# A change to a kernel

A Trainium2 kernel in raw Bass. Each change is traced through the code before it is run; then its result is given, and at the end why.

## The inputs

The reference program's inputs, by name, type and shape:

~~~text
L0_attn_x: float32 [8, 512, 256]
L0_attn_Wq: float32 [256, 256]
L0_attn_bq: float32 [256]
L0_attn_Wk: float32 [256, 256]
L0_attn_bk: float32 [256]
L0_attn_Wv: float32 [256, 256]
L0_attn_bv: float32 [256]
L0_attn_Wo: float32 [256, 256]
L0_attn_bo: float32 [256]
L0_attn_R: float32 [16, 16]
L0_ffn_wg: float32 [256, 8]
L0_ffn_w1: float32 [8, 256, 1024]
L0_ffn_b1: float32 [8, 1024]
L0_ffn_w2: float32 [8, 1024, 256]
L0_ffn_b2: float32 [8, 256]
~~~

## The kernel

This version passes the check below. Parts that the changes do not touch are left out, as marked.

~~~python
from contextlib import ExitStack
import concourse.bass as bass
from concourse import mybir
F32 = mybir.dt.float32
BF16 = mybir.dt.bfloat16
F16 = mybir.dt.float16
I32 = mybir.dt.int32
ALU = mybir.AluOpType
ACT = mybir.ActivationFunctionType
AX = mybir.AxisListType
P = 128
HEAD_DIM = 16
EPS_LN = 1e-5
EPS_Z = 1e-8
# ... lines 15 to 18 left out
def macaron_kernel(nc, x, Wq, bq, Wk, bk, Wv, bv, Wo, bo, R, wg, w1, b1, w2, b2, out):
    NBAT, SEQ, D = x.shape
    E, _, F = w1.shape
    T = NBAT * SEQ
    KD = D // P
    NJ = SEQ // P
    FM = F // P
    CAP = int(CAPACITY_FACTOR * T / E)
    NS = CAP // P
    HALF = CAP // 2
    SLOTS = E * CAP
    ROW = D + EXTRA
    QSCALE = 1.0 / float(HEAD_DIM) ** 0.5
    GT, ID, SHIFT, RSTD = D + C_GATE, D + C_ID, D + C_SHIFT, D + C_RSTD
# ... lines 33 to 37 left out
    with ExitStack() as ctx:
        def sb(name, shape, dt=F32):
            return ctx.enter_context(nc.sbuf_tensor(name, shape, dt))
        def sem(name):
            return ctx.enter_context(nc.semaphore(name))
# ... lines 43 to 45 left out
        ones = sb("ones", [P, P])
        ones_b = sb("ones_b", [P, P], BF16)
# ... lines 48 to 54 stand in the diff
        ids = sb("ids", [P, T // P])
        exponent = sb("exponent", [P, NJ])
        eps = sb("eps", [P, NJ])
        filler = sb("filler", [P, 1, ROW])
        w_raw = sb("w_raw", [P, 4, KD, D])
# ... lines 60 to 130 left out
        kf = in_spare(2 * KD, KD)
        o_tok = in_spare(3 * KD, KD).rearrange("p k t -> p (k t)")
# ... lines 133 to 139 left out
            return spare_rows[:, block * NJ * D:(block + 1) * NJ * D]
        qf = [in_rows(i).rearrange("p (k t) -> p k t", k=KD) for i in range(2)]
# ... lines 142 to 154 stand in the diff
        s_zero = sem("s_zero")
        s_rzero = sem("s_rzero")
# ... lines 157 to 168 left out
        s_x2 = sem("s_x2")
# ... lines 170 to 179 left out
        s_rxlo = sem("s_rxlo")
        s_rlg = sem("s_rlg")
        s_rtop = sem("s_rtop")
        s_req = sem("s_req")
        s_rdl = sem("s_rdl")
# ... lines 185 to 194 left out
        s_rpm = sem("s_rpm")
# ... lines 196 to 233 left out
        s_qkps = sem("s_qkps")
        s_qk = sem("s_qk")
        s_qk2 = sem("s_qk2")
        s_vps = sem("s_vps")
# ... lines 238 to 244 stand in the diff
        s_kt = sem("s_kt")
        s_kvps = sem("s_kvps")
        s_kv = sem("s_kv")
        s_ops = sem("s_ops")
        s_o = sem("s_o")
        s_otp = sem("s_otp")
        s_ohi = sem("s_ohi")
        s_olo = sem("s_olo")
        s_yps = sem("s_yps")
# ... lines 254 to 259 stand in the diff
        ALL_SLOTS = 16 * NS * E // 2
        def steps(eng, first, loop_from, loop_to, last, body):
            for n in range(first, loop_from):
                body(n, n // 2, n)
            with eng.Fori(0, (loop_to - loop_from) // 2) as i:
                for u in range(2):
                    body(loop_from + u + 2 * i, (loop_from + u) // 2 + i, loop_from + u)
            for n in range(loop_to, last):
                body(n, n // 2, n)
# ... lines 269 to 275 left out
            return xT_first if r < NBAT and r % 2 == 0 else [r_xT_hi[:, :, :], r_xT_lo[:, :, :]]
        def route_bank(r):
# ... lines 278 to 283 stand in the diff
            def load_rows(n):
                sp.dma_start(rows_first[:, n, :, 0:D],
                             x_rows[n * SEQ:(n + 1) * SEQ, :].rearrange("(j p) d -> p j d", p=P)
                             ).then_inc(s_rx[n], 16)
            def fill(ph):
                sp.dma_start(routed[ph].rearrange("(n p) d -> p n d", p=P),
                             filler[:, :, :].to_broadcast([P, SLOTS // P, ROW])).then_inc(s_fill[ph], 16)
# ... lines 291 to 333 left out
            for hd in range(P // HEAD_DIM):
                at = slice(hd * HEAD_DIM, (hd + 1) * HEAD_DIM)
# ... lines 336 to 362 left out
            steps(sp, 2, 2, NBAT, NBAT, attention_traffic)
# ... lines 364 to 369 left out
            steps(sp, E + 2, E + 2, 2 * E, 2 * E, load_both)
# ... lines 371 to 375 left out
        def _(pool):
            pool.memset(filler[:, :, :], 0.0).then_inc(s_const, 1)
            pool.memset(ident[:, :], 0.0).then_inc(s_const, 1)
            pool.memset(ones[:, :], 1.0).then_inc(s_const, 1)
            pool.memset(ones_b[:, :], 1.0).then_inc(s_const, 1)
            pool.memset(exponent[:, :], -0.5).then_inc(s_const, 1)
            pool.memset(eps[:, :], EPS_LN).then_inc(s_const, 1)
            pool.iota(rank_i[:, :], pattern=[[-1, E]], base=E, channel_multiplier=0).then_inc(s_const, 1)
            pool.iota(ids_i[:, :], pattern=[[P, T // P]], base=0, channel_multiplier=1).then_inc(s_const, 1)
            pool.wait_ge(s_const, 8)
            pool.memset(filler[:, :, ID:ID + 1], FAR).then_inc(s_const, 1)
            pool.affine_select(out=ident[:, :], in_=ident[:, :], compare_op=ALU.not_equal, fill=1.0,
# ... lines 388 to 394 stand in the diff
            pool.tensor_copy(ids[:, :], ids_i[:, :]).then_inc(s_const, 1)
            assert N_CONST == 13
            pool.wait_ge(s_const, N_CONST)
            pool.tensor_copy(rank[:, :], rank_i[:, :]).then_inc(s_const, 1)
            pool.affine_select(out=same_head[:, :], in_=minus_half_head[:, :], compare_op=ALU.is_ge, fill=0.0,
# ... lines 400 to 407 stand in the diff
                pool.wait_ge(s_rvar, n + 1)
                pool.tensor_tensor(at, at, eps[:, :, None], ALU.add).then_inc(s_rve, 1)
                pool.wait_ge(s_rve, n + 1)
                pool.tensor_tensor(route_rows(r)[:, :, RSTD:RSTD + 1], at, exponent[:, :, None],
                                   ALU.pow).then_inc(s_rrs, 1)
            def route_scatter(n, h, r):
                ph = r // NBAT
                pool.wait_ge(s_fill[ph], 16)
                pool.wait_ge(s_ridx, n + 1)
                pool.wait_ge(s_rgate, n + 1)
                if r >= NBAT:
                    pool.wait_ge(s_rid, n - NBAT + 1)
                else:
                    pool.wait_ge(s_rid_first, 1)
                pool.wait_ge(s_rsh, n + 1)
                pool.sem_inc(s_scatter_go, 1)
                for j in range(NJ):
                    landed = s_rscat_first if ph == 0 else s_rscat[r % 2]
                    pool.indirect_dma_start(routed[ph], bass.IndirectOffsetOnAxis(ap=route_idx(r)[:, j:j + 1], axis=0),
                                            route_rows(r)[:, j, :], None, bounds_check=SLOTS - 1,
                                            oob_is_err=False).then_inc(landed, 16)
            for n in range(NBAT):
                route_rstd(n, n // 2, n)
            for n in range(NBAT):
                route_scatter(n, n // 2, n)
            def w2_high(n, h, r):
# ... lines 434 to 437 left out
                for i in range(2):
                    nc.gpsimd.tensor_scalar(w2_hi[:, i * FM // 2:(i + 1) * FM // 2, :],
                                            w2_sb[r % 2][:, i * FM // 2:(i + 1) * FM // 2, :],
                                            W_SCALE, None, ALU.mult).then_inc(s_w2hi, 1)
# ... lines 442 to 455 left out
            steps(pool, 0, 0, E - 2, E, slots_out)
            def add_bo(n, h, r):
                pool.wait_ge(s_ax[r % 2], 16 * (h + 1))
                if r >= 2:
                    pool.wait_ge(s_x2, n - 1)
                pool.tensor_tensor(xb[r % 2][:, :, :], x1[r % 2][:, :, :],
                                   bo_sb[:, :, :].to_broadcast([P, NJ, D]), ALU.add).then_inc(s_xb, 1)
            def norm_rstd(n, h, r):
                at = a_mv[:, :, 1:2]
                pool.wait_ge(s_avar, n + 1)
                pool.tensor_tensor(at, at, eps[:, :, None], ALU.add).then_inc(s_ave, 1)
                pool.wait_ge(s_ave, n + 1)
                if r >= 1:
                    pool.wait_ge(s_axn, n)
# ... lines 470 to 486 stand in the diff
            steps(pool, E, E, 2 * E - 2, 2 * E, slots_out)
        @block.scalar
        def _(act):
            for i in range(4):
                act.wait_ge(s_wT_pe, i + 1)
                nc.scalar.activation(wT_hi[:, i, :, :].rearrange("p k d -> p (k d)"), ps[:, i, :], ACT.Copy,
                                     scale=W_SCALE).then_inc(s_wT, 1)
            act.wait_ge(s_wT_pe, 5)
            nc.scalar.mul(b1_cols[:, :], ps[:, 4, 0:E * FM], H_SCALE).then_inc(s_wT, 1)
            nc.scalar.mul(qk_bias[:, :], ps[:, 4, E * FM:E * FM + 2 * KD], QSCALE).then_inc(s_wT, 1)
            def route_norm(n, h, r):
                at = route_rows(r)
# ... lines 499 to 503 left out
                for j in range(NJ):
                    ins = nc.scalar.activation(route_xn(r)[:, j, :], at[:, j, 0:D], ACT.Identity,
                                               scale=at[:, j, RSTD:RSTD + 1], bias=at[:, j, SHIFT:SHIFT + 1])
                ins.then_inc(s_rxn, 1)
# ... lines 508 to 514 left out
            def route_exp(n, h, r):
                act.wait_ge(s_rdl, n + 1)
                if r >= 1:
                    act.wait_ge(s_rsum, n)
                nc.scalar.activation(r_ex[:, :, :], r_dl[:, :, :], ACT.Exp,
                                     scale=1.0 / W_SCALE).then_inc(s_rex, 1)
# ... lines 521 to 544 left out
            def relu(n, h, r):
                if r >= 1:
                    act.wait_ge(s_y, NS * n)
                for m in range(FM):
# ... lines 549 to 552 left out
                    for dst, done in ((hT_hi[:, m, :], s_hhi), (h_full[:, m % 2, :], s_hf)):
                        nc.scalar.activation(dst.rearrange("p (a t) -> p a t", a=2), ps[:, b:b + 2, 0:HALF],
# ... lines 555 to 564 left out
            steps(act, 0, 2, E - 2, E, expert)
            def norm(n, h, r):
# ... lines 567 to 569 left out
                for j in range(NJ):
                    ins = nc.scalar.activation(a_xn[:, j, :], x1[r % 2][:, j, :], ACT.Identity,
# ... lines 572 to 583 stand in the diff
                        act.wait_ge(s_yps, n - 1)
                    nc.scalar.copy(oT_hi, feat_banks(0)).then_inc(s_ohi, 1)
                if early:
                    for c in range(2 * KD):
                        act.wait_ge(s_qk, 2 * KD * n + c + 1)
                        if c == 0 and r >= 1:
                            act.wait_ge(s_fps, 2 * KD * n)
                        nc.scalar.activation(qk2[:, c, :], qk[:, c, :], ACT.Square).then_inc(s_qk2, 1)
# ... lines 592 to 617 stand in the diff
        @block.tensor
        def _(pe):
            pe.wait_ge(s_const, N_CONST)
            pe.wait_ge(s_wload, 16 * 7)
            for i in range(4):
                for k in range(KD):
                    for m in range(KD):
                        mm = nc.tensor.transpose(ps[:, i, k * D + m * P:k * D + (m + 1) * P],
                                                 w_raw[:, i, m, k * P:(k + 1) * P], ident[:, :])
                mm.then_inc(s_wT_pe, 1)
            nb = E * FM + 2 * KD
            nc.tensor.transpose(ps[:, 4, 0:nb], bias_rows[:, :], ident[0:nb, 0:nb]).then_inc(s_wT_pe, 1)
# ... lines 630 to 632 left out
            def product(dst, pairs):
                for i, (stationary, moving) in enumerate(pairs):
                    mm = nc.tensor.matmul(dst, stationary, moving, start=(i == 0), stop=(i == len(pairs) - 1))
                return mm
            def rows_T(n, h, r):
                b = route_bank(r)
                pe.wait_ge(s_rxn, n + 1)
                if r > NBAT:
                    pe.wait_ge(s_rxlo, n)
                elif 2 <= r < NBAT:
                    pe.wait_ge(s_rxlo, n - 1)
                for j in range(NJ):
                    for k in range(KD):
                        mm = nc.tensor.transpose(ps[:, b + k, j * P:(j + 1) * P],
                                                 route_xn(r)[:, j, k * P:(k + 1) * P], ident[:, :])
                mm.then_inc(s_rtp, 1)
            def logits(n, h, r):
                pe.wait_ge(s_rxlo, n + 1)
                if r >= 1:
                    pe.wait_ge(s_rdl, n)
# ... lines 653 to 659 stand in the diff
            def counts(n, h, r):
                pe.wait_ge(s_roh, n + 1)
                if r % NBAT == 0:
                    pe.wait_ge(s_zero, r // NBAT + 1)
                else:
                    pe.wait_ge(s_rseen, n - r // NBAT)
# ... lines 666 to 672 stand in the diff
                for back in range(1, NJ):
                    mm = nc.tensor.matmul(dst[:, back:NJ, :], ones_b[:, :], oh[:, 0:NJ - back, :],
                                          start=False, stop=(back == NJ - 1))
                mm.then_inc(s_rcnt, 1)
            rows_T(0, 0, 0)
            for n in range(NBAT + 1):
                if n + 1 < NBAT:
                    rows_T(n + 1, (n + 1) // 2, n + 1)
                if n < NBAT:
                    logits(n, n // 2, n)
                if n >= 1:
                    counts(n - 1, (n - 1) // 2, n - 1)
            def slots_T(n, h, r):
                pe.wait_ge(s_xs, n + 1)
                for c in range((NS + 1) // 2):
                    if c == 2 and r % E:
                        pe.wait_ge(s_hf, FM * n - 1)
                    for s in range(2 * c, min(2 * c + 2, NS)):
                        for k in range(KD):
                            at = k * 2 * P + (s - 2 * c) * P
                            mm = nc.tensor.transpose(ps[:, T_BANKS[c], at:at + P],
                                                     xs[:, s, k * P:(k + 1) * P], ident[:, :])
                    mm.then_inc(s_xtp, 1)
            def hidden(n, h, r):
                pe.wait_ge(s_xlo, 3 * n + 3)
                pe.wait_ge(s_w1lo, KD * (n + 1))
                for m in range(FM):
# ... lines 700 to 703 left out
                    for k in range(KD):
                        for i, (w_part, x_part) in enumerate(parts):
                            for a in range(2):
                                mm = nc.tensor.matmul(ps[:, b + a, 0:HALF], w_part[:, k, m * P:(m + 1) * P],
                                                      x_part[:, k, a * HALF:(a + 1) * HALF],
                                                      start=(k == 0 and i == 0), stop=(k == KD - 1 and i == 2))
                    mm.then_inc(s_h, 1)
            def expert_out(n, h, r):
                pe.wait_ge(s_hhi, FM * (n + 1))
                pe.wait_ge(s_w2lo, 2 * (n + 1))
                for s in range(NS):
# ... lines 715 to 717 left out
                    for w_part in (w2_hi, w2_lo):
                        for m in range(FM):
                            nc.tensor.matmul(ps[:, b, 0:D], hT_hi[:, m, s * P:(s + 1) * P], w_part[:, m, :],
# ... lines 721 to 723 left out
                    for m in range(FM):
                        mm = nc.tensor.matmul(ps[:, b, 0:D], hT_lo[:, m, s * P:(s + 1) * P], w2_hi[:, m, :],
                                              start=False, stop=(m == FM - 1))
                    mm.then_inc(s_y, 1)
# ... lines 728 to 730 left out
                    slots_T(n + 1, h, r + 1)
                expert_out(n, h, r)
# ... lines 733 to 744 stand in the diff
                        for k in range(KD):
                            mm = nc.tensor.transpose(ps[:, k, j * P:(j + 1) * P],
                                                     a_xn[:, j, k * P:(k + 1) * P], ident[:, :])
                    mm.then_inc(s_atp, 1)
# ... lines 749 to 779 stand in the diff
                                ).then_inc(s_qkps, 1)
                if late:
                    pe.wait_ge(s_o, b + 1)
                    for j in range(NJ):
                        for k in range(KD):
                            mm = nc.tensor.transpose(ps[:, k, j * P:(j + 1) * P],
# ... lines 786 to 793 stand in the diff
                                      for x_part, w_part in ((a_xT_hi, wT_hi), (a_xT_hi, wT_lo), (a_xT_lo, wT_hi))])
                    mm.then_inc(s_vps, 1)
                if late:
                    pe.wait_ge(s_olo, b + 1)
                    for j in range(NJ):
                        mm = product(tok_banks(0)[:, j, :],
                                     [(o_part[:, m, j * P:(j + 1) * P], w_part[:, 3, m, :]) for m in range(KD)
                                      for o_part, w_part in ((oT_hi, wT_hi), (oT_hi, wT_lo), (oT_lo, wT_hi))])
# ... lines 802 to 812 stand in the diff
                        for m in range(KD):
# ... lines 814 to 838 stand in the diff
        def _(dve):
            dve.memset(r_heads[:, :], 0.0).then_inc(s_rzero, 1)
            dve.memset(r_seen[0][:, 0, :], 0.0).then_inc(s_zero, 1)
            dve.wait_ge(s_const, N_CONST + 1)
            nc.vector.tensor_copy(rows_first[:, :, :, ID].rearrange("p n j -> p n j"),
                                  ids[:, :].rearrange("p (n j) -> p n j", j=NJ)).then_inc(s_rid_first, 1)
            def route_stats(n, h, r):
# ... lines 846 to 848 left out
                else:
                    dve.wait_ge(s_x2, n - NBAT + 1)
                for j in range(NJ):
                    ins = nc.vector.bn_stats(r_st[r % 2][:, j, :], x_at[:, j, 0:D])
                ins.then_inc(s_rst, 1)
# ... lines 854 to 860 left out
                for j in range(NJ):
                    ins = nc.vector.bn_aggr(route_mv(r)[:, j, :], r_st[r % 2][:, j, :])
                ins.then_inc(s_rvar, 1)
            def route_low(n, h, r):
                hi, lo = route_xT(r)
                dve.wait_ge(s_rxhi, n + 1)
                nc.vector.tensor_tensor(lo, feat_banks(route_bank(r)), hi, ALU.subtract).then_inc(s_rxlo, 1)
            def route_shift(n, h, r):
                x_at = route_rows(r)
                dve.wait_ge(s_rrs, n + 1)
                nc.vector.scalar_tensor_tensor(out=x_at[:, :, SHIFT:SHIFT + 1], in0=route_mv(r)[:, :, 0:1],
# ... lines 872 to 878 stand in the diff
                nc.vector.tensor_reduce(r_top[:, :], lg, AX.X, ALU.max).then_inc(s_rtop, 1)
                dve.wait_ge(s_rtop, n + 1)
                nc.vector.tensor_tensor(r_eq[:, :, :], lg, r_top[:, :, None].to_broadcast(wide),
                                        ALU.is_ge).then_inc(s_req, 1)
                if r >= 1:
                    dve.wait_ge(s_rex, n)
                nc.vector.tensor_tensor(r_dl[:, :, :], lg, r_top[:, :, None].to_broadcast(wide),
                                        ALU.subtract).then_inc(s_rdl, 1)
                dve.wait_ge(s_req, n + 1)
                nc.vector.tensor_tensor(r_sc[:, :, :], r_eq[:, :, :], rank[:, None, :].to_broadcast(wide),
                                        ALU.mult).then_inc(s_rsc, 1)
                dve.wait_ge(s_rsc, n + 1)
                nc.vector.tensor_reduce(best[:, :], r_sc[:, :, :], AX.X, ALU.max).then_inc(s_rbest, 1)
                dve.wait_ge(s_rbest, n + 1)
                if r >= 2:
                    dve.wait_ge(s_rcnt, n - 1)
                nc.vector.tensor_tensor(oh[:, :, :], r_sc[:, :, :], best[:, :, None].to_broadcast(wide),
                                        ALU.is_equal).then_inc(s_roh, 1)
            def route_seen(n, h, r):
                oh, seen, nxt = r_oh[r % 2], r_seen[r % 2], r_seen[1 - r % 2]
                if r % NBAT == NBAT - 1:
                    return
                dve.wait_ge(s_roh, n + 1)
                with nc.allow_low_precision(reason="counts up to 4, exact in bfloat16"):
                    nc.vector.tensor_reduce(r_sumj[:, :], oh[:, :, :].rearrange("p j e -> p e j"), AX.X,
                                            ALU.add).then_inc(s_rsumj, 1)
                skipped = r // NBAT
                dve.wait_ge(s_rsumj, n + 1 - skipped)
                if r >= 1:
                    dve.wait_ge(s_rcnt, n)
                if r % NBAT == 0:
                    dve.wait_ge(s_zero, r // NBAT + 1)
                nc.vector.tensor_tensor(nxt[:, 0, :], seen[:, 0, :], r_sumj[:, :], ALU.add).then_inc(s_rseen, 1)
            def route_place(n, h, r):
                x_at = route_rows(r)
                dve.wait_ge(s_rex, n + 1)
                nc.vector.tensor_reduce(r_sum[:, :], r_ex[:, :, :], AX.X, ALU.add).then_inc(s_rsum, 1)
                dve.wait_ge(s_rsum, n + 1)
# ... lines 917 to 923 stand in the diff
                                        ALU.mult).then_inc(s_rgate, 1)
                dve.wait_ge(s_rpm, n + 1)
                nc.vector.tensor_reduce(r_pos[:, :], r_pm[:, :, :], AX.X, ALU.add).then_inc(s_rpos, 1)
                dve.wait_ge(s_rpos, n + 1)
                nc.vector.scalar_tensor_tensor(out=r_slot[:, :], in0=r_best[r % 2][:, :], scalar=-float(CAP),
                                               in1=r_pos[:, :], op0=ALU.mult, op1=ALU.add).then_inc(s_rslot, 1)
                nc.vector.tensor_scalar(r_over[:, :], r_pos[:, :], float(CAP), FAR, ALU.is_gt,
                                        ALU.mult).then_inc(s_rover, 1)
                dve.wait_ge(s_rslot, n + 1)
                dve.wait_ge(s_rover, n + 1)
                nc.vector.scalar_tensor_tensor(out=route_idx(r)[:, :], in0=r_slot[:, :], scalar=float(SLOTS - 1),
                                               in1=r_over[:, :], op0=ALU.add, op1=ALU.add).then_inc(s_ridx, 1)
            def projections_low():
                for i in range(4):
                    dve.wait_ge(s_wT, i + 1)
                    nc.vector.scalar_tensor_tensor(out=wT_lo[:, i, :, :].rearrange("p k d -> p (k d)"),
                                                   in0=ps[:, i, :], scalar=W_SCALE,
                                                   in1=wT_hi[:, i, :, :].rearrange("p k d -> p (k d)"),
                                                   op0=ALU.mult, op1=ALU.subtract).then_inc(s_wTlo, 1)
                dve.wait_ge(s_wg, 16)
                nc.vector.tensor_scalar(wg_hi[:, :, :], wg_sb[:, :, :], W_SCALE, None, ALU.mult).then_inc(s_wghi, 1)
                dve.wait_ge(s_wghi, 1)
                nc.vector.scalar_tensor_tensor(out=wg_lo[:, :, :], in0=wg_sb[:, :, :], scalar=W_SCALE,
                                               in1=wg_hi[:, :, :], op0=ALU.mult, op1=ALU.subtract).then_inc(s_wglo, 1)
# ... lines 948 to 963 left out
            def slots_norm(n, h, r):
                at = xe[r % 2]
# ... lines 966 to 968 left out
                for s in range(NS):
                    ins = nc.vector.tensor_scalar(xs[:, s, :], at[:, s, 0:D], at[:, s, RSTD:RSTD + 1],
# ... lines 971 to 981 left out
            def w2_low(n, h, r, i):
                at = slice(i * FM // 2, (i + 1) * FM // 2)
# ... lines 984 to 998 left out
            def slots_add(n, h, r):
                at = xe[r % 2]
                for s in range(NS):
# ... lines 1002 to 1011 left out
                    nc.vector.scalar_tensor_tensor(out=y_rows[r % 2][:, s, :], in0=y_b[:, q, :],
                                                   scalar=at[:, s, GT:GT + 1], in1=at[:, s, 0:D],
                                                   op0=ALU.mult, op1=ALU.add).then_inc(s_yrow, 1)
            def expert(n, h, r):
                hn = h if r % 2 == 0 else h + 1
                for m in range(FM):
# ... lines 1018 to 1020 left out
                    if m == FM // 2 and r % E != E - 1:
                        slots_norm(n + 1, hn, r + 1)
                if r % E != E - 1:
                    slots_T_low(n + 1, hn, r + 1)
                    w1_low(n + 1, hn, r + 1)
# ... lines 1026 to 1030 left out
            steps(dve, 0, 2, E - 2, E, expert)
            def norm_stats(n, h, r):
                dve.wait_ge(s_ax[r % 2], 16 * (h + 1))
                for j in range(NJ):
                    ins = nc.vector.bn_stats(a_st[:, j, :], x1[r % 2][:, j, :])
                ins.then_inc(s_ast, 1)
                dve.wait_ge(s_ast, n + 1)
                dve.sem_inc(s_aggr_go, 1)
                for j in range(NJ):
                    ins = nc.vector.bn_aggr(a_mv[:, j, :], a_st[:, j, :])
                ins.then_inc(s_avar, 1)
            def norm_shift(n, h, r):
                dve.wait_ge(s_ars, n + 1)
                if r >= 1:
                    dve.wait_ge(s_axn, n)
# ... lines 1046 to 1052 stand in the diff
                if late:
# ... lines 1054 to 1084 stand in the diff
                if early:
                    dve.wait_ge(s_vps, n + 1)
                    if r >= 2:
                        dve.wait_ge(s_kvps, n - 1)
                    nc.vector.scalar_tensor_tensor(out=vt[r % 2][:, :, :], in0=tok_banks(2), scalar=1.0 / W_SCALE,
                                                   in1=bv_sb[:, :, :].to_broadcast([P, NJ, D]),
                                                   op0=ALU.mult, op1=ALU.add).then_inc(s_v, 1)
                if r < NBAT - 1:
                    norm_shift(n + 1, hn, r + 1)
                if late:
                    dve.wait_ge(s_yps, b + 1)
                    dve.wait_ge(s_xb, b + 1)
                    if rb >= 2:
                        dve.wait_ge(s_rscat[rb % 2], 16 * NJ * hb)
                        dve.wait_ge(s_keep[rb % 2], 16 * hb)
                    nc.vector.scalar_tensor_tensor(out=rows[rb % 2][:, :, 0:D], in0=tok_banks(0), scalar=1.0 / W_SCALE,
                                                   in1=xb[rb % 2][:, :, :], op0=ALU.mult,
                                                   op1=ALU.add).then_inc(s_x2, 1)
# ... lines 1103 to 1124 stand in the diff
            steps(dve, E, E, 2 * E - 2, 2 * E, expert)
_INS = ["L0_attn_x", "L0_attn_Wq", "L0_attn_bq", "L0_attn_Wk", "L0_attn_bk", "L0_attn_Wv", "L0_attn_bv",
        "L0_attn_Wo", "L0_attn_bo", "L0_attn_R", "L0_ffn_wg", "L0_ffn_w1", "L0_ffn_b1", "L0_ffn_w2", "L0_ffn_b2"]
_OUTS = [((8, 512, 256), "float32")]
def kernel(**inputs):
# ... lines 1130 to 1139 left out
    for i, (shape, dtype) in enumerate(_OUTS):
# ... lines 1141 to 1146 left out
~~~

## The check

Each version is built for the chip and then run in the instruction-level simulator with its race detector on. The run must end, and the outputs must be finite and agree with the reference within bounds. A version can fail by a data race, a semaphore race, a deadlock, NaN or inf, wrong values, a read of memory that it has not written, or a refusal by the build. The simulator fills memory that was never written with NaN and refuses most reads of bytes that still belong to an earlier tile. The race detector takes semaphore waits and drains, with what follows from them, as order. Queue order serves between TensorE's matmuls and transposes, except in the row-tile case below; on another engine it does not order a compute instruction's write after an earlier compute instruction's read, whatever the distance. It also counts as data races, when nothing orders them, two engines on one PSUM bank and 32-partition quadrant, reads included; two matmuls from different row tiles of one tiling mode into one bank and quadrant; and two Pool instructions in which different Q7 cores both read or both write the same 16 partitions, the cores being counted from each operand's start partition. A wait on an engine's compute instruction covers its earlier compute instructions. Most reads of SBUF or PSUM bytes last written under another tensor's name are refused, padding included.

## Change 1, to the kernel above

~~~diff
--- before.py
+++ after.py
@@ -48,7 +48,6 @@
         upto = sb("upto", [P, P], BF16)
         same_head = sb("same_head", [P, P])
         minus_half_head = sb("minus_half_head", [P, P])
-        head_cols = sb("head_cols", [P, P // HEAD_DIM])
         rank_i = sb("rank_i", [P, E], I32)
         rank = sb("rank", [P, E])
         ids_i = sb("ids_i", [P, T // P], I32)
@@ -142,13 +141,14 @@
         kt = [in_rows(2 + i).rearrange("p (j d) -> p j d", j=NJ) for i in range(2)]
         vt = [in_rows(4 + i).rearrange("p (j d) -> p j d", j=NJ) for i in range(2)]
         xb = [in_rows(6 + i).rearrange("p (j d) -> p j d", j=NJ) for i in range(2)]
-        heads = D // HEAD_DIM
-        zt = sb("zt", [P, NJ * heads])
-        zr = [sb(f"zr{i}", [P, NJ * heads]) for i in range(2)]
-        kv = sb("kv", [P, KD, P])
+        NH = P // HEAD_DIM
+        zt = sb("zt", [P, NJ * KD, NH])
+        zr = sb("zr", [P, NJ * KD, NH])
+        kv = sb("kv", [P, KD, P + NH])
         ps = ctx.enter_context(nc.psum_tensor("ps", [P, 8, 512], F32))
         def feat_banks(b):
             return ps[:, b:b + 2, :]
+        OUT_BANKS = [(2 + i, 3 * i, min(3, NJ * KD - 3 * i)) for i in range((NJ * KD + 2) // 3)]
         def tok_banks(b):
             return ps[:, b:b + 2, :].rearrange("p b (j d) -> p (b j) d", d=D)
         s_const = sem("s_const")
@@ -238,7 +238,6 @@
         s_v = sem("s_v")
         s_fps = sem("s_fps")
         s_f = sem("s_f")
-        s_zps = sem("s_zps")
         s_zt = sem("s_zt")
         s_z = sem("s_z")
         s_ktps = sem("s_ktps")
@@ -254,6 +253,7 @@
         s_aggr_go = sem("s_aggr_go")
         s_scatter_go = sem("s_scatter_go")
         s_split_go = sem("s_split_go")
+        LOGITS, COUNTS = [3, 6], [2, 7]
         T_BANKS = [6, 7, 0]
         N_CONST = 13
         ALL_ROUTED = 16 * NJ * NBAT // 2
@@ -278,6 +278,7 @@
             return 0 if r < NBAT and r % 2 == 0 else 4
         def route_idx(r):
             return idx_first[:, r, :] if r < NBAT else r_idx[r % 2]
+        QK_ORDER = [1, 2, 0, 3]
         block = ctx.enter_context(nc.Block())
         @block.sync
         def _(sp):
@@ -388,7 +389,7 @@
                                base=0, pattern=[[-1, P]], channel_multiplier=1).then_inc(s_const, 1)
             pool.affine_select(out=upto[:, :], in_=ones_b[:, :], compare_op=ALU.is_ge, fill=0.0,
                                base=0, pattern=[[1, P]], channel_multiplier=-1).then_inc(s_const, 1)
-            nh = P // HEAD_DIM
+            nh = NH
             pool.affine_select(out=minus_half_head[:, :], in_=ones[:, :], compare_op=ALU.is_ge, fill=0.0,
                                base=0, pattern=[[-HEAD_DIM, nh], [0, HEAD_DIM]],
                                channel_multiplier=1).then_inc(s_const, 1)
@@ -400,8 +401,9 @@
                                base=HEAD_DIM - 1, pattern=[[HEAD_DIM, nh], [0, HEAD_DIM]],
                                channel_multiplier=-1).then_inc(s_const, 1)
             pool.wait_ge(s_const, N_CONST + 2)
-            pool.tensor_copy(head_cols[:, :],
-                             same_head[:, :].rearrange("p (h d) -> p h d", d=HEAD_DIM)[:, :, 0]).then_inc(s_const, 1)
+            pool.tensor_copy(kv[:, :, P:P + NH],
+                             same_head[:, :].rearrange("p (a h d) -> p a h d", a=1, d=HEAD_DIM)[:, :, :, 0]
+                             .to_broadcast([P, KD, NH])).then_inc(s_const, 1)
             pool.tensor_scalar(minus_half_head[:, :], same_head[:, :], -0.5, None, ALU.mult).then_inc(s_const, 1)
             def route_rstd(n, h, r):
                 at = route_mv(r)[:, :, 1:2]
@@ -470,17 +472,17 @@
                 pool.tensor_tensor(a_rs[:, :, 1:2], at, exponent[:, :, None], ALU.pow).then_inc(s_ars, 1)
             def attend(n, h, r):
                 hb = h - 1 if r % 2 == 0 else h
+                if r >= 2:
+                    route_scatter(NBAT + n - 2, NBAT // 2 + h - 1, NBAT + r - 2)
+                if r < NBAT - 1:
+                    norm_rstd(n + 1, h, r + 1)
                 if r < NBAT:
                     add_bo(n, h, r)
-                if r < NBAT - 1:
-                    norm_rstd(n + 1, h, r + 1)
-                if r >= 1:
+                if 1 <= r <= NBAT:
                     route_rstd(NBAT + n - 1, NBAT // 2 + hb, NBAT + r - 1)
-                if r >= 1:
-                    route_scatter(NBAT + n - 1, NBAT // 2 + hb, NBAT + r - 1)
             pool.wait_ge(s_bload, 48)
             norm_rstd(0, 0, 0)
-            steps(pool, 0, 3, NBAT - 1, NBAT + 1, attend)
+            steps(pool, 0, 3, NBAT - 1, NBAT + 2, attend)
             w2_high(E, E // 2, E)
             for q in s_keep:
                 pool.wait_ge(q, 16 * NBAT // 2)
@@ -572,12 +574,14 @@
                                                scale=a_rs[:, j, 1:2], bias=a_rs[:, j, 0:1])
                 ins.then_inc(s_axn, 1)
             def attend(n, h, r):
-                early, late = r < NBAT, r >= 1
+                early, late, placed = r < NBAT, 1 <= r <= NBAT, r >= 2
                 if early:
                     act.wait_ge(s_atp, n + 1)
                     if r >= 1:
                         act.wait_ge(s_vps, n)
                     nc.scalar.copy(a_xT_hi[:, :, :], feat_banks(0)).then_inc(s_axhi, 1)
+                if placed:
+                    route_exp(NBAT + n - 2, h, NBAT + r - 2)
                 if late:
                     act.wait_ge(s_otp, n)
                     if r >= 2:
@@ -592,26 +596,28 @@
                 if r < NBAT - 1:
                     norm(n + 1, h, r + 1)
                 if early:
-                    for c in range(2 * KD):
+                    for c in range(KD):
                         act.wait_ge(s_fps, 2 * KD * n + c + 1)
                         if c == 0 and r >= 2:
                             act.wait_ge(s_ops, n - 1)
-                        if c == KD and r >= 1:
-                            act.wait_ge(s_ktps, n)
-                        dst = qf[r % 2][:, c, :] if c < KD else kf[:, c - KD, :]
-                        nc.scalar.activation(dst, ps[:, 4 + c, :], ACT.Exp).then_inc(s_f, 1)
+                        nc.scalar.activation(qf[r % 2][:, c, :], ps[:, 4 + c, :], ACT.Exp).then_inc(s_f, 1)
                 if late:
                     route_norm(NBAT + n - 1, h, NBAT + r - 1)
+                if early:
+                    for c in range(KD):
+                        act.wait_ge(s_fps, 2 * KD * n + KD + c + 1)
+                        if c == 0 and r >= 1:
+                            act.wait_ge(s_ktps, n)
+                        nc.scalar.activation(kf[:, c, :], ps[:, 4 + KD + c, :], ACT.Exp).then_inc(s_f, 1)
+                if late:
                     route_evacuate(NBAT + n - 1, h, NBAT + r - 1)
                 if early:
                     act.wait_ge(s_ktps, n + 1)
                     if r >= 2:
                         act.wait_ge(s_kvps, n - 1)
                     nc.scalar.copy(kt[r % 2][:, :, :], tok_banks(6)).then_inc(s_kt, 1)
-                if late:
-                    route_exp(NBAT + n - 1, h, NBAT + r - 1)
             norm(0, 0, 0)
-            steps(act, 0, 3, NBAT - 1, NBAT + 1, attend)
+            steps(act, 0, 3, NBAT - 1, NBAT + 2, attend)
             w1_high(E, E // 2, E)
             slots_T(E, E // 2, E)
             steps(act, E, E, 2 * E - 2, 2 * E, expert)
@@ -653,7 +659,7 @@
                     pe.wait_ge(s_req, n)
                 x_hi, x_lo = route_xT(r)
                 for j in range(NJ):
-                    mm = product(ps[:, 3, j * E:(j + 1) * E],
+                    mm = product(ps[:, LOGITS[r // NBAT], j * E:(j + 1) * E],
                                  [(x[:, k, j * P:(j + 1) * P], w[:, k, :]) for k in range(KD)
                                   for x, w in ((x_hi, wg_hi), (x_hi, wg_lo), (x_lo, wg_hi), (x_lo, wg_lo))])
                 mm.then_inc(s_rlg, 1)
@@ -666,7 +672,7 @@
                 if r >= 1:
                     pe.wait_ge(s_rpm, n)
                 oh = r_oh[r % 2]
-                dst = ps[:, 2, 0:NJ * E].rearrange("p (j e) -> p j e", e=E)
+                dst = ps[:, COUNTS[r // NBAT], 0:NJ * E].rearrange("p (j e) -> p j e", e=E)
                 nc.tensor.matmul(dst, upto[:, :], oh[:, :, :], start=True, stop=False)
                 nc.tensor.matmul(dst, ones_b[:, :], r_seen[r % 2][:, :, :].to_broadcast([P, NJ, E]),
                                  start=False, stop=False)
@@ -733,12 +739,10 @@
             slots_T(0, 0, 0)
             steps(pe, 0, 2, E - 2, E, expert)
             def attend(n, h, r):
-                early, late = r < NBAT, r >= 1
+                early, late, placed = r < NBAT, 1 <= r <= NBAT, r >= 2
                 b, rb = n - 1, r - 1
                 if early:
                     pe.wait_ge(s_axn, n + 1)
-                    if r >= 1:
-                        pe.wait_ge(s_zt, n)
                     if r >= 2:
                         pe.wait_ge(s_x2, n - 1)
                     for j in range(NJ):
@@ -749,31 +753,38 @@
                 if late:
                     pe.wait_ge(s_kt, b + 1)
                     pe.wait_ge(s_v, b + 1)
-                    if rb >= 1:
-                        pe.wait_ge(s_rdl, NBAT + b)
-                        pe.wait_ge(s_req, NBAT + b)
                     for m in range(KD):
-                        mm = product(ps[:, 3, m * P:(m + 1) * P],
+                        mm = product(ps[:, 2, m * P:(m + 1) * P],
                                      [(kt[rb % 2][:, j, m * P:(m + 1) * P], vt[rb % 2][:, j, m * P:(m + 1) * P])
                                       for j in range(NJ)])
                     mm.then_inc(s_kvps, 1)
+                if placed:
+                    logits(NBAT + n - 2, h, NBAT + r - 2)
+                if late:
                     pe.wait_ge(s_kv, b + 1)
-                    if rb >= 1:
-                        pe.wait_ge(s_rpm, NBAT + b)
-                    for j in range(NJ):
-                        for m in range(KD):
-                            mm = nc.tensor.matmul(tok_banks(2)[:, j, m * P:(m + 1) * P],
+                    for bank, first, blocks in OUT_BANKS:
+                        for g in range(first, first + blocks):
+                            j, m = g // KD, g % KD
+                            at = (g - first) * (P + NH)
+                            mm = nc.tensor.matmul(ps[:, bank, at:at + P + NH],
                                                   qf[rb % 2][:, m, j * P:(j + 1) * P], kv[:, m, :],
                                                   start=True, stop=True)
                     mm.then_inc(s_ops, 1)
+                if placed:
+                    counts(NBAT + n - 2, h, NBAT + r - 2)
                 if early:
                     pe.wait_ge(s_axlo, n + 1)
                     if r >= 1:
                         pe.wait_ge(s_kt, n)
-                    if r >= 2:
-                        pe.wait_ge(s_rxlo, NBAT + n - 1)
-                    for c in range(2 * KD):
+                    for i, c in enumerate(QK_ORDER):
                         w, m = c // KD, c % KD
+                        if c == 0 and late:
+                            pe.wait_ge(s_o, b + 1)
+                        if c == 2 and placed:
+                            pe.wait_ge(s_rdl, NBAT + n - 1)
+                            pe.wait_ge(s_req, NBAT + n - 1)
+                        if c == 3 and placed:
+                            pe.wait_ge(s_rpm, NBAT + n - 1)
                         product(ps[:, 4 + c, :],
                                 [(w_part[:, w, k, m * P:(m + 1) * P], x_part[:, k, :]) for k in range(KD)
                                  for w_part, x_part in ((wT_hi, a_xT_hi), (wT_hi, a_xT_lo), (wT_lo, a_xT_hi))]
@@ -786,8 +797,6 @@
                                                      o_tok[:, j * D + k * P:j * D + (k + 1) * P], ident[:, :])
                     mm.then_inc(s_otp, 1)
                 if early:
-                    if r >= 1:
-                        pe.wait_ge(s_o, b + 1)
                     for j in range(NJ):
                         mm = product(tok_banks(2)[:, j, :],
                                      [(x_part[:, k, j * P:(j + 1) * P], w_part[:, 2, k, :]) for k in range(KD)
@@ -802,11 +811,16 @@
                     mm.then_inc(s_yps, 1)
                 if early:
                     for c in range(2 * KD):
-                        pe.wait_ge(s_qk, 2 * KD * n + c + 1)
+                        if c == 0:
+                            pe.wait_ge(s_qk, 2 * KD * (n + 1))
                         nc.tensor.matmul(ps[:, 4 + c, :], r_heads[:, :], qk[:, c, :], start=True, stop=False)
                         pe.wait_ge(s_qk2, 2 * KD * n + c + 1)
                         nc.tensor.matmul(ps[:, 4 + c, :], minus_half_head[:, :], qk2[:, c, :],
                                          start=False, stop=True).then_inc(s_fps, 1)
+                if late:
+                    if early:
+                        pe.wait_ge(s_f, 2 * KD * n + KD)
+                    rows_T(NBAT + b, h, NBAT + rb)
                 if early:
                     pe.wait_ge(s_f, 2 * KD * (n + 1))
                     for j in range(NJ):
@@ -814,25 +828,9 @@
                             mm = nc.tensor.transpose(tok_banks(6)[:, j, m * P:(m + 1) * P],
                                                      kf[:, m, j * P:(j + 1) * P], ident[:, :])
                     mm.then_inc(s_ktps, 1)
-                if late:
-                    rows_T(NBAT + b, h, NBAT + rb)
-                if early:
-                    if late:
-                        pe.wait_ge(s_x2, b + 1)
-                    for j in range(NJ):
-                        for m in range(KD):
-                            at = j * heads + m * (P // HEAD_DIM)
-                            mm = nc.tensor.matmul(ps[:, 0, at:at + P // HEAD_DIM], qf[r % 2][:, m, j * P:(j + 1) * P],
-                                                  head_cols[:, :], start=True, stop=True)
-                    mm.then_inc(s_zps, 1)
-                if late:
-                    if early:
-                        pe.wait_ge(s_v, n + 1)
-                    logits(NBAT + b, h, NBAT + rb)
-                    counts(NBAT + b, h, NBAT + rb)
             pe.wait_ge(s_const, N_CONST + 4)
             pe.wait_ge(s_rload, 16 * (P // HEAD_DIM))
-            steps(pe, 0, 3, NBAT - 1, NBAT + 1, attend)
+            steps(pe, 0, 3, NBAT - 1, NBAT + 2, attend)
             slots_T(E, E // 2, E)
             steps(pe, E, E, 2 * E - 2, 2 * E, expert)
         @block.vector
@@ -872,7 +870,7 @@
                                                scalar=-1.0, in1=x_at[:, :, RSTD:RSTD + 1],
                                                op0=ALU.mult, op1=ALU.mult).then_inc(s_rsh, 1)
             def route_choose(n, h, r):
-                lg = ps[:, 3, 0:NJ * E].rearrange("p (j e) -> p j e", e=E)
+                lg = ps[:, LOGITS[r // NBAT], 0:NJ * E].rearrange("p (j e) -> p j e", e=E)
                 wide = [P, NJ, E]
                 oh, seen, nxt, best = r_oh[r % 2], r_seen[r % 2], r_seen[1 - r % 2], r_best[r % 2]
                 dve.wait_ge(s_rlg, n + 1)
@@ -917,7 +915,7 @@
                 nc.vector.reciprocal(r_inv[:, :], r_sum[:, :]).then_inc(s_rinv, 1)
                 dve.wait_ge(s_rcnt, n + 1)
                 nc.vector.tensor_tensor(r_pm[:, :, :], r_oh[r % 2][:, :, :],
-                                        ps[:, 2, 0:NJ * E].rearrange("p (j e) -> p j e", e=E),
+                                        ps[:, COUNTS[r // NBAT], 0:NJ * E].rearrange("p (j e) -> p j e", e=E),
                                         ALU.mult).then_inc(s_rpm, 1)
                 dve.wait_ge(s_rinv, n + 1)
                 nc.vector.tensor_scalar(x_at[:, :, GT:GT + 1], r_inv[:, :, None], 0.5, None,
@@ -1046,7 +1044,7 @@
                 nc.vector.scalar_tensor_tensor(out=a_rs[:, :, 0:1], in0=a_mv[:, :, 0:1], scalar=-1.0,
                                                in1=a_rs[:, :, 1:2], op0=ALU.mult, op1=ALU.mult).then_inc(s_ash, 1)
             def attend(n, h, r):
-                early, late = r < NBAT, r >= 1
+                early, late, placed = r < NBAT, 1 <= r <= NBAT, r >= 2
                 b, rb = n - 1, r - 1
                 hb = h - 1 if r % 2 == 0 else h
                 hn = h if r % 2 == 0 else h + 1
@@ -1054,31 +1052,46 @@
                     dve.wait_ge(s_kvps, b + 1)
                     if rb >= 1:
                         dve.wait_ge(s_ops, b)
-                    nc.vector.tensor_tensor(kv[:, :, :], ps[:, 3, 0:D].rearrange("p (m e) -> p m e", e=P),
+                    nc.vector.tensor_tensor(kv[:, :, 0:P], ps[:, 2, 0:D].rearrange("p (m e) -> p m e", e=P),
                                             same_head[:, None, :].to_broadcast([P, KD, P]),
                                             ALU.mult).then_inc(s_kv, 1)
                 if early:
                     dve.wait_ge(s_axhi, n + 1)
                     nc.vector.tensor_tensor(a_xT_lo[:, :, :], feat_banks(0), a_xT_hi[:, :, :],
                                             ALU.subtract).then_inc(s_axlo, 1)
+                if placed:
+                    route_choose(NBAT + n - 2, h, NBAT + r - 2)
+                    route_seen(NBAT + n - 2, h, NBAT + r - 2)
                 if late:
+                    def out_blocks(bank, blocks):
+                        return ps[:, bank, 0:blocks * (P + NH)].rearrange("p (g c) -> p g c", c=P + NH)
                     dve.wait_ge(s_ops, b + 1)
+                    for bank, first, blocks in OUT_BANKS:
+                        nc.vector.tensor_scalar(zt[:, first:first + blocks, :], out_blocks(bank, blocks)[:, :, P:P + NH],
+                                                EPS_Z, None, ALU.add).then_inc(s_zt, 1)
+                    dve.wait_ge(s_zt, len(OUT_BANKS) * (b + 1))
+                    nc.vector.reciprocal(zr[:, :, :], zt[:, :, :]).then_inc(s_z, 1)
                     dve.wait_ge(s_z, b + 1)
                     if rb >= 1:
                         dve.wait_ge(s_otp, b)
-                    nc.vector.tensor_tensor(o_tok.rearrange("p (g e) -> p g e", e=HEAD_DIM),
-                                            tok_banks(2).rearrange("p j (g e) -> p (j g) e", e=HEAD_DIM),
-                                            zr[rb % 2][:, :, None].to_broadcast([P, NJ * heads, HEAD_DIM]),
-                                            ALU.mult).then_inc(s_o, 1)
-                if early:
-                    for c in range(2 * KD):
-                        dve.wait_ge(s_qkps, 2 * KD * n + c + 1)
-                        if c == 0 and r >= 1:
+                    for bank, first, blocks in OUT_BANKS:
+                        ins = nc.vector.tensor_tensor(
+                            o_tok[:, first * P:(first + blocks) * P].rearrange("p (g a e) -> p g a e", g=blocks,
+                                                                               e=HEAD_DIM),
+                            out_blocks(bank, blocks)[:, :, 0:P].rearrange("p g (a e) -> p g a e", e=HEAD_DIM),
+                            zr[:, first:first + blocks, :, None].to_broadcast([P, blocks, NH, HEAD_DIM]), ALU.mult)
+                    ins.then_inc(s_o, 1)
+                if placed:
+                    route_place(NBAT + n - 2, h, NBAT + r - 2)
+                if r < NBAT - 1:
+                    norm_stats(n + 1, hn, r + 1)
+                if early:
+                    for i, c in enumerate(QK_ORDER):
+                        dve.wait_ge(s_qkps, 2 * KD * n + i + 1)
+                        if i == 0 and r >= 1:
                             dve.wait_ge(s_fps, 2 * KD * n)
                         nc.vector.tensor_scalar(qk[:, c, :], ps[:, 4 + c, :], QSCALE / W_SCALE, qk_bias[:, c:c + 1],
                                                 ALU.mult, ALU.add).then_inc(s_qk, 1)
-                if r < NBAT - 1:
-                    norm_stats(n + 1, hn, r + 1)
                 if late:
                     dve.wait_ge(s_ohi, b + 1)
                     nc.vector.tensor_tensor(oT_lo, feat_banks(0), oT_hi, ALU.subtract).then_inc(s_olo, 1)
@@ -1103,22 +1116,13 @@
                     route_stats(NBAT + b, NBAT // 2 + hb, NBAT + rb)
                     route_shift(NBAT + b, NBAT // 2 + hb, NBAT + rb)
                     route_low(NBAT + b, NBAT // 2 + hb, NBAT + rb)
-                if early:
-                    dve.wait_ge(s_zps, n + 1)
-                    nc.vector.tensor_scalar(zt[:, :], ps[:, 0, 0:NJ * heads], EPS_Z, None, ALU.add).then_inc(s_zt, 1)
-                    dve.wait_ge(s_zt, n + 1)
-                    nc.vector.reciprocal(zr[r % 2][:, :], zt[:, :]).then_inc(s_z, 1)
-                if late:
-                    route_choose(NBAT + b, NBAT // 2 + hb, NBAT + rb)
-                    route_seen(NBAT + b, NBAT // 2 + hb, NBAT + rb)
-                    route_place(NBAT + b, NBAT // 2 + hb, NBAT + rb)
             dve.wait_ge(s_const, N_CONST + 4)
             dve.wait_ge(s_wT, 6)
             dve.wait_ge(s_rcnt, NBAT)
             nc.vector.memset(r_seen[0][:, 0, :], 0.0).then_inc(s_zero, 1)
             norm_stats(0, 0, 0)
             norm_shift(0, 0, 0)
-            steps(dve, 0, 3, NBAT - 1, NBAT + 1, attend)
+            steps(dve, 0, 3, NBAT - 1, NBAT + 2, attend)
             w1_low(E, E // 2, E)
             slots_norm(E, E // 2, E)
             slots_T_low(E, E // 2, E)
~~~

### Trace

1. Hunks in order.
 - SBUF: `head_cols` goes; `zt` and `zr` become single `[P, 8, 8]` tensors; `kv` grows to `[P, 2, 136]`; `OUT_BANKS` appears.
 - Semaphores: `s_zps` goes. `LOGITS = [3, 6]`, `COUNTS = [2, 7]` and `QK_ORDER = [1, 2, 0, 3]` are added.
 - Pool: the head columns are copied into `kv[:, :, P:P + NH]`. `attend` is reordered, with the scatter one trip later and trips up to `NBAT + 2`.
 - ACT: `route_exp` moves one trip later; the Exp loop is split into qf and kf halves around `route_norm`.
 - PE: the kv product moves to bank 2, the outputs to `OUT_BANKS`, logits and counts to a later trip; q/k projections follow `QK_ORDER`; `rows_T` moves before the kf transposes; the z matmuls go.
 - DVE: zt, zr and o come from `OUT_BANKS`; the choose and place steps move; the qk evacuation follows `QK_ORDER`.

2. Shapes. With D = 256, SEQ = 512 and HEAD_DIM = 16: KD = 2, NJ = 4, NH = 8 and NBAT = 8. `OUT_BANKS` = (2,0,3), (3,3,3), (4,6,2). Three blocks of 136 fp32 make 408 columns, within the 512 of a bank, which is what the Trainium skill's PSUM page allows one matmul group to stay inside. `start=True` clears only written-bits, and each block is a single matmul, so no partial sum is lost. SBUF shrinks: kv gains 64 bytes, while one `zr` of 256 bytes and `head_cols` of 32 bytes go.

3. Who writes the head columns of kv? Pool copies `same_head[...][:, :, :, 0]` (shape [P, 1, 8]) broadcast to [P, 2, 8], after `pool.wait_ge(s_const, N_CONST + 2)`. The count still runs 13, 14 (rank), 15 (same_head), 16 (this copy), 17 (minus_half_head). PE waits `N_CONST + 4` = 17 before `attend`. DVE later writes only `kv[:, :, 0:P]`. Every byte that the 136-column matmul reads is therefore written first under the name `kv`.

4. Bank 4 as an output bank. At trip n = 2, `rows_T(8)` from trip 1 had filled banks 4 and 5. Does the output matmul overwrite unread rows? `logits(8, ...)` comes before it on PE and has `pe.wait_ge(s_rxlo, n + 1)`, that is 9. DVE's `route_low` raises it after waiting for ACT's `s_rxhi`. Both readers are done. At n = 1 there is no earlier `rows_T`, and trip 0's `s_f` wait of 4 frees bank 4.

5. Banks 2 and 3. The kv product at trip n goes to bank 2 after `s_v` reaches n. Outputs follow `s_kv`. The v product follows the late wait on `s_o`, so removing its own wait leaves no hole. Projection c = 0 into bank 4 also has `pe.wait_ge(s_o, b + 1)`, which covers the zt and o reads.

6. Banks 6 and 7. Logits at trip 2 write bank 6 after `s_kt` reaches 2. Projection c = 2 waits `s_rdl` and `s_req` at 9; `s_req` itself follows `s_rtop`, so all three logits reads are past. Projection c = 3 waits `s_rpm` at 9, the read of the counts. At n = 9 neither early nor late holds, and the last kt transposes (trip 7) were waited for at trip 8. These banks hold up.

7. Routing buffers now live one trip longer. Could ACT's `route_evacuate(NBAT+n-1)` overwrite the rows that `logits(NBAT+n-2)` reads? Its own lines are left out, but `route_exp(NBAT+n-2)` earlier on ACT waits `s_rdl` at NBAT+n-1, which DVE raises after `s_rlg`. The order follows.

8. Projection order at trip n = 0. PE runs c = 1, 2, 0, 3, each with `.then_inc(s_qkps, 1)`. DVE runs `for i, c in enumerate(QK_ORDER)` with `dve.wait_ge(s_qkps, 2 * KD * n + i + 1)`, so position, not c, matches PE's count. DVE then writes `qk[:, c, :]` and increments `s_qk`. The values become: `s_qk` = 1 after qk[:, 1], 2 after qk[:, 2], 3 after qk[:, 0], 4 after qk[:, 3].

9. Who counts on `s_qk`? PE's head matmuls were adapted: at c = 0, `pe.wait_ge(s_qk, 2 * KD * (n + 1))`, which is 4 at n = 0, so all four slices stand. The other consumer is ACT's Square loop, which no hunk touches:
 `for c in range(2 * KD):`
 `act.wait_ge(s_qk, 2 * KD * n + c + 1)`
 `nc.scalar.activation(qk2[:, c, :], qk[:, c, :], ACT.Square)`
 This still takes count c + 1 to mean that slice c is written.

10. By hand at n = 0. c = 0: waits for 1, reads qk[:, 0], but 1 certifies only qk[:, 1]; slice 0 needs 3. c = 1: waits for 2, slice 1 is there. c = 2: waits for 3, slice 2 is there. c = 3: waits for 4, there. Exactly one read, that of slice 0, is too early.

11. Does another wait order that read? On ACT before it at n = 0 come only `s_atp` and the copy raising `s_axhi`; late and placed are false, and `s_fps` is waited for only when `r >= 1`. In a middle trip (n = 4), `act.wait_ge(s_otp, n)` stands before the loop. PE's `s_otp` transposes follow all four projections, yet those wait for `s_o`, not for `s_qk` of this trip, and DVE's qk writes come after `s_o`. `s_fps` at 4n concerns the previous trip. So in trips 0 to 7 nothing orders DVE's write of qk[:, 0] with ACT's read: they are two engines on the same SBUF bytes.

12. Form of the failure. DVE still has qk[:, 2] to produce when `s_qk` reaches 1, so ACT would read old bytes of slice 0. `qk` is declared in left-out lines, so whether those bytes were written before is not shown. The conflict itself does not depend on that.

13. Remaining places. ACT's qf Exp waits count `s_fps`, which PE still raises in natural c order, so 4n+1 and 4n+2 are right for banks 4 and 5. `rows_T` waits `s_f` at 4n + 2, after both reads. kf waits `s_ktps` at n before overwriting. Pool's scatter at trip n needs `s_ridx` from DVE's `route_place`, which precedes `norm_stats(n + 1)` there; Pool's `norm_rstd(n + 1)` follows the scatter, so no circle shows. `zt` is rewritten by DVE after the previous reciprocal, whose `s_z` DVE waited for; `zr` is rewritten only after the next `s_zt`, and PE's `s_ops` chain passes through `s_kv`, behind DVE's `s_o` multiplies.

14. Weighing. Banks, counts, space and operand shapes close; one consumer of `s_qk` keeps the old order. The unordered pair is present on every schedule from the first attention trip, before any later trip could matter. Stale values, or an unwritten read if slice 0 was never written, would be a consequence of it. The forecast is a data race on `qk[:, 0, :]` between DVE's `tensor_scalar` and ACT's Square; an unwritten read is the lesser alternative.

Verdict before the run: it fails with a data race (chance of passing: 4 in 100).

### Result

The version failed with a data race.

~~~text
RaceCondition: Single-core race (core 0)
WRITE(w_raw) without proper synchronization with prior op READ(w_raw) which is Activation instruction #228, but this WRITE is only synchronized with Activation instructions through #227.
Prior Instruction I-1554 : ACT Activation wait:S[s_qk]>=1 out=[dt.float32@arena_set:[[5120, 128], [1, 512]]] in=[dt.float32@w_raw_set:[[2048, 128], [1, 512]], 0, 1, 0] func=ActivationFunctionType.Square  update:S[s_qk2]++1
Current Instruction I-7433 : DVE TensorScalarPtr wait:S[s_qkps]>=3 out=[dt.float32@w_raw_set:[[2048, 128], [1, 512]]] in=[dt.float32@ps_set+2048:[[4096, 128], [1, 512]], 0.00390625, dt.float32@qk_bias_set:[[4, 128], [1, 1]]] op0=AluOpType.mult reverse0=False op1=AluOpType.add reverse1=False apply_transpose=False is_tensor_scalar_addr=False is_scalar_tensor_tensor=False is_tensor_tensor_scan=False negate_second_output=False  update:S[s_qk]++1
~~~

## Trying a fix

Steps 9 to 11 found this fault: I-1554 is ACT's Square of slice 0 behind `s_qk>=1`, and I-7433 is DVE's third evacuation (`s_qkps>=3`) writing slice 0. The message calls `qk`'s bytes `w_raw`. The Square needs each slice's position in `QK_ORDER`.

~~~diff
--- before.py
+++ after.py
@@ -590,5 +590,5 @@
                 if early:
                     for c in range(2 * KD):
-                        act.wait_ge(s_qk, 2 * KD * n + c + 1)
+                        act.wait_ge(s_qk, 2 * KD * n + QK_ORDER.index(c) + 1)
                         if c == 0 and r >= 1:
                             act.wait_ge(s_fps, 2 * KD * n)
~~~

Slices 0 to 3 now wait for counts 3, 1, 2 and 4 past `2 * KD * n`, each naming that slice's write. The Squares stay in natural order, so PE's `s_qk2` waits still match. DVE's evacuations never wait for this trip's Squares, so no circle arises. The remaining risk is a second race or deadlock in the delayed routing, partly in left-out lines; the printed waits of that part close. Chance of passing: 87 in 100.

The patched version passed the check.

The pass confirms that waits of 3, 1, 2 and 4 order all four Squares after their slices, with `s_qk2` still rising in natural order. It shows neither values nor order on a chip, where the patched version was not run. The patch cures the fault with one line. It gives up an overlap: the Squares of slices 1 and 2 queue behind slice 0's wait for 3. The Squares could instead be issued in `QK_ORDER`, with the `s_fps` wait before the first of them and PE's waits on `s_qk2` changed to match.

## Why change 1 failed

A wait for a count on a semaphore that one engine's compute instructions raise certifies the increments up to that count, in the order in which that engine raises them, with its earlier compute instructions, but not its later ones. That semaphore waits make the order between engines comes from the check. Before the change DVE wrote the slices in natural order, so count c + 1 covered slice c.

A chip would be exposed too: the Trainium skill's architecture overview says engines run in parallel and synchronise only through semaphores, so ACT could square old bytes (not run).

The trace in hindsight. Steps 8 to 11 decided it: position against slice, ACT's unchanged wait, and no other wait between.

Step 12 left open where `qk` is declared. The message puts its bytes in `w_raw`, which PE's first transposes read as the raw weights, so the first stale read is likely of old weights rather than of unwritten bytes.

Step 7 rested partly on `route_evacuate`, whose lines are left out. The places held sound in steps 2 to 7 and 13 stand unchanged in the patched version, which passes; that settles them for the simulator only.

To carry over. When a producer's loop is reordered under one counting semaphore, list every wait on that semaphore and check that each count, or another wait, still orders the slice's write before the read. Then do the same for the semaphore that this consumer raises.
